# A change to a kernel

A Trainium2 kernel in raw Bass. Each change is traced through the code before it is run; then its result is given, and at the end why.

## The kernel

This version passes the check below. Parts that the changes do not touch are left out, as marked.

~~~python
import math
from contextlib import ExitStack
import numpy as np
import concourse.bass as bass
from concourse import mybir
P = 128
ALU = mybir.AluOpType
ACT = mybir.ActivationFunctionType
F32 = mybir.dt.float32
FR = mybir.dt.float32r
BF16 = mybir.dt.bfloat16
I32 = mybir.dt.int32
# ... lines 13 to 16 left out
class Turn:
    def __init__(self, i, c, u=2):
        self.i, self.c, self.u = i, c, u
    def plus(self, d):
        return Turn(self.i, self.c + d, self.u)
# ... lines 22 to 36 left out
    def n_from(self, first):
        return not isinstance(self.i, int) or self.n >= first
    def within(self, end):
        return not isinstance(self.i, int) or 0 <= self.n < end
def xattn_ffn_kernel(nc, x, ctx_in, pos, Wq, Wkv, Wout, bout, Wg, W1, W2, W3, out):
    B, N, D = x.shape
    CD = ctx_in.shape[2]
    E, H, _ = W1.shape
    TOKENS = B * N
    T = TOKENS // P
    KC = D // P
    HEADS, HD = 32, 8
    RG = 4
    GH = 4
    GW = GH * HD
    TR = 4
    SCALE = float(np.float32(1.0) / np.sqrt(np.float32(HD)))
    H2 = 64
    HP = P + H2
    RC = TOKENS + P
    NBLK = 2 * TOKENS // P + E - 1
    SPARE = E - 1
# ... lines 59 to 65 stand in the diff
    XOWN = 8
    assert N == 64 and P == 2 * N and T % 8 == 0 and CD == P and D == 2 * P
# ... lines 68 to 74 stand in the diff
        def sb(name, shape, dt=F32):
            return es.enter_context(nc.sbuf_tensor(name, shape, dt))
        def sem(name):
            return es.enter_context(nc.semaphore(name))
        ps_s = es.enter_context(nc.psum_tensor("logit_banks", [P, RG * 512], F32))
        ps_qkv = es.enter_context(nc.psum_tensor("qkv_banks", [P, 1024], F32))
        ps_nd = es.enter_context(nc.psum_tensor("bank6", [P, 512], F32))
        ps_tr = es.enter_context(nc.psum_tensor("bank7", [P, 512], F32))
        banks = [ps_s[:, n * 512:(n + 1) * 512] for n in range(RG)] + [ps_qkv[:, 0:512], ps_qkv[:, 512:1024],
# ... lines 84 to 90 left out
        xres = sb("xres", [P, T, D])
        late_x = xres[:, XOWN:T, :].rearrange("p t d -> p (t d)")
        w12b = late_x[:, 0:E * D].rearrange("p (e d) -> p e d", e=E)
        w3_raw = late_x[:, E * D:E * D + KC * E * (HP + H2)].rearrange("p (c e h) -> p c e h", c=KC, e=E)
        exp_i = sb("exp_i", [1, NBLK], I32)
# ... lines 96 to 119 left out
        seen = sb("seen", [P, E], BF16)
        place = sb("place", [P, E])
        place2 = sb("place2", [P, 2, E])
        slots = sb("slots", [P, TR, 2], I32)
        ident = sb("ident", [P, P])
        tri = sb("tri", [P, P], BF16)
        ones_bf = sb("ones_bf", [P, P], BF16)
        mask32 = sb("mask32", [P, 32])
# ... lines 128 to 134 stand in the diff
        iota_ei = sb("iota_ei", [P, E], I32)
        region = sb("region", [P, E])
        region_g = sb("region_g", [P, NG, E])
        gap = sb("gap", [P, T])
        lean = sb("lean", [P, 2])
        half_of = sb("half_of", [P, 1])
        blk_w = sb("blk_w", [P, 8])
        dest_i = sb("dest_i", [P, T, 2], I32)
# ... lines 143 to 152 left out
        RB = 8
        blocks_io = sb("blocks_io", [P, RB * (RW + D)])
        w12a = blocks_io[:, 0:2 * E * D].rearrange("p (w e d) -> p w e d", w=2, e=E)
        xb = blocks_io[:, 0:RB * RW].rearrange("p (n r) -> p n r", r=RW)
        y_sb = blocks_io[:, RB * RW:RB * (RW + D)].rearrange("p (n d) -> p n d", d=D)
# ... lines 158 to 164 left out
        row_i = sb("row_i", [1, NBLK], I32)
# ... lines 166 to 186 left out
        rest_row = sb("rest_row", [P, 1])
        rest_exp = sb("rest_exp", [P, 1])
        rest_i = sb("rest_i", [P, 2], I32)
        kqT_third = sb("kqT_third", [P, 512])
        blk_dest = sb("blk_dest", [P, RB], I32)
        with ExitStack() as startup:
            def first(name, shape):
# ... lines 194 to 199 stand in the diff
        with ExitStack() as attention:
            def early(name, shape):
                return attention.enter_context(nc.sbuf_tensor(name, shape, F32))
            xT = early("xT", [P, TR, 3 * P])
            ropes = early("ropes", [P, 2, 512])
            late = early("late", [P, 6144])
            mid = early("mid", [P, 3072])
# ... lines 207 to 215 left out
        x_hi = sb("x_hi", [P, 2, D], FR)
        x_lo = sb("x_lo", [P, 2, D], FR)
        h_hi = sb("h_hi", [P, 2, 2, P], FR)
        h_lo = sb("h_lo", [P, 2, 2, P], FR)
        gated = sb("gated", [P, 2, HP + H2])
        act_h = xn[:, :, 0:H]
        y_in = sb("y_in", [P, 4, 2, 2, D])
# ... lines 223 to 229 stand in the diff
        w3_twice = sem("w3_twice")
        in_tile = [sem("in_even"), sem("in_odd")]
        pool_const = sem("pool_const")
        pool_step = sem("pool_step")
        dve_const = sem("dve_const")
        dve_step = sem("dve_step")
        rope_tables = sem("rope_tables")
# ... lines 237 to 262 left out
        blk_in = [sem(f"blk_in{n}") for n in range(RB)]
# ... lines 264 to 267 left out
        y_out = [sem(f"y_out{n}") for n in range(RB)]
        dest_done = sem("dest_done")
        gap_done, lean_done = sem("gap_done"), sem("lean_done")
        full_in, rest_in = sem("full_in"), sem("rest_in")
        wg_done, wg_sb = sem("wg_done"), sem("wg_sb")
        y_back = [sem(f"y_back{n}") for n in range(4)]
        half_done, o_done = sem("half_done"), sem("o_done")
        o_stored = [sem(f"o_stored{n}") for n in range(4)]
        N_POOL_CONST, N_DVE_CONST, N_W = 10, 11, 2
# ... lines 277 to 282 stand in the diff
        def weight_copy(n):
            ps = wt_banks[n % 4]
            if n < NW12:
                hi = w12_hi[:, n // KC, n % KC, :]
                return hi, ps[:, 0:2 * H], [(w12_lo[:, n // KC, n % KC, :], ps[:, 0:2 * H], hi)]
            e = n - NW12
            rest = w3_hi[H2:P, e, 1, :]
# ... lines 290 to 293 left out
        def is_first(t, ahead):
            return isinstance(t.i, int) and t.c == -ahead
        def unrolled(t):
            return isinstance(t.i, int)
        JOIN = 7
        def joined(ffn_body, b):
            def do(stage, k):
                if k.within(NBLK):
                    stage(k)
            ffn_body(do, Turn(0, b, RB))
        def tile(n):
            return Turn(0, n, TR)
# ... lines 306 to 308 left out
        def wait_past(eng, semaphore, value):
            if not (isinstance(value, int) and value <= 0):
                eng.wait_ge(semaphore, value)
        def pipeline(body):
            def do(stage, t, *args):
                if t.within(T):
                    stage(t, *args)
            for c in range(-6, T):
                body(do, Turn(0, c, TR))
        def blocks(eng, body, first, after, prepare=None):
            def do(stage, b):
# ... lines 320 to 326 stand in the diff
            return min(g for g in GROUPS if g >= 2 * v + 2)
        def blocks_before(g):
            return min(2 * g + E - 1, NBLK)
# ... lines 330 to 337 stand in the diff
            return [v for v in range(UNITS) if load_at[v] + 4 == c]
        def starts_group(v):
            return v == 0 or group_of(v) != group_of(v - 1)
        def pad_experts(eng, first):
            counts = [eng.alloc_register(f"count{first + n}") for n in range(E // 2)]
            eng.load(counts, cnt_i[0:1, first:first + E // 2])
            for n, reg in enumerate(counts):
                rows = eng.snap(reg, min_val=0, max_val=TOKENS)
                eng.dma_start(routed[bass.ds(rows + (first + n) * RC, P), :], pad_row[:]).then_inc(pad_in, 16)
        def upto(value):
            return min(value, T) if isinstance(value, int) else value
        def upto2(value):
            return min(value, 2 * T) if isinstance(value, int) else value
        @block.sync
        def _(sp):
            def load_tile(t):
                wait_past(sp, xb_done, t.n - 1)
                wait_past(sp, xT_done, t.n - 1)
                sp.dma_start(x_sb[:, t.par, :], x_rows[bass.ds(t.times(P), P), :]).then_inc(in_tile[t.par], 16)
# ... lines 357 to 365 stand in the diff
            def load_ffn(c):
                if c in (-5, -4):
                    half = c + 5
                    some = slice(E // 2 * half, E // 2 * half + E // 2)
                    for w, W in enumerate((W1, W2)):
                        sp.dma_start(w12a[:, w, some], W[some, 0:P, :].rearrange("e h d -> h e d"))\
                            .then_inc(wf12_in[half], 16)
# ... lines 373 to 388 left out
            def body(do, t):
                do(send_max, t.plus(1))
                if t.n_from(-4):
                    do(load_tile, t.plus(6))
                if t.c == 2:
                    sp.wait_ge(pool_const, N_POOL_CONST)
                load_ffn(t.c)
                if t.c == T1 + 9:
                    sp.wait_ge(full_done, 2)
# ... lines 398 to 404 stand in the diff
                wait_past(sp, dest_done, b.n - RB + 1)
                apart(sp)
                row = sp.value_load(row_i[0:1, bass.ds(b.n, 1)], min_val=0, max_val=E * RC + (SPARE - 1) * P)
                sp.dma_start(xb[:, b.slot(RB), :], routed[bass.ds(row, P), :]).then_inc(blk_in[b.slot(RB)], 16)
            def load_results(v):
                if starts_group(v):
# ... lines 411 to 420 stand in the diff
                    .then_inc(o_stored[v % 4], 16)
            sp.wait_ge(full_in, 32)
            for par in range(TR):
                sp.wait_ge(scattered[par], 32 * len(range(par, T1, TR)))
            def move_units(it):
                for v in units_loaded(it):
                    load_results(v)
                for v in units_combined(it - 1):
                    store_unit(v)
            for c in range(NBLK):
                if c == FULL:
# ... lines 432 to 436 left out
                load_block(Turn(0, c, RB))
                if c == 2 * RB:
# ... lines 439 to 441 left out
                if c == FULL - 1:
                    sp.wait_ge(rest_done, 2)
                    sp.dma_start(row_i[0:1, FULL:NBLK], rest_i[FULL:NBLK, 0:1]).then_inc(rest_in, 16)
                    sp.dma_start(exp_i[0:1, FULL:NBLK], rest_i[FULL:NBLK, 1:2]).then_inc(rest_in, 16)
                move_units(c - RB - 1)
            for c in range(NBLK - RB - 1, load_at[-1] + 6):
# ... lines 448 to 451 left out
        def _(pool):
            nc.gpsimd.memset(minus_half[:], -0.5).then_inc(pool_const, 1)
            nc.gpsimd.memset(ident[:], 0.0).then_inc(pool_step, 1)
# ... lines 455 to 457 left out
            pool.wait_ge(pool_step, 4)
            nc.gpsimd.affine_select(out=ident[:], in_=ident[:], compare_op=ALU.not_equal, fill=1.0, base=0,
                                    pattern=[[-1, P]], channel_multiplier=1).then_inc(pool_const, 1)
            nc.gpsimd.affine_select(out=mask32[:], in_=mask32[:], compare_op=ALU.is_ge, fill=0.0, base=0,
                                    pattern=[[-4, 32]], channel_multiplier=1).then_inc(pool_step, 1)
            pool.wait_ge(pool_step, 5)
            nc.gpsimd.affine_select(out=mask32[:], in_=mask32[:], compare_op=ALU.is_ge, fill=0.0, base=3,
# ... lines 465 to 471 stand in the diff
            nc.gpsimd.memset(ones_g[:], 1.0).then_inc(pool_const, 1)
            nc.gpsimd.memset(half_of[:], 0.5).then_inc(pool_const, 1)
            def pair(t):
                j = t.c + 4
                kinds = slice(0 if t.plus(4).within(T) else 1, 2 if t.plus(-2).within(T) else 1)
                if kinds.start == 0:
                    pool.wait_ge(mv1_done, t.n + 5)
                if kinds.stop == 2:
                    pool.wait_ge(mv2_done, t.n - 1)
                nc.gpsimd.tensor_scalar(var_eps[:, j, kinds], mv[:, j, kinds, 1], EPS, None, ALU.add)\
                    .then_inc(eps_done, 1)
                nc.gpsimd.tensor_scalar(negmean[:, j, kinds], mv[:, j, kinds, 0], -1.0, None, ALU.mult)\
# ... lines 484 to 488 left out
                if kinds.start == 0:
                    nc.gpsimd.tensor_tensor(std1[:, j:j + 1], var_eps[:, j, 0:1], rstd[:, j, 0:1], ALU.mult)\
                        .then_inc(std_done, 1)
                if kinds.stop == 2:
                    pool.wait_ge(negmean_done, j + 1)
                    nc.gpsimd.tensor_tensor(bias[:, j, 1:2], negmean[:, j, 1:2], rstd[:, j, 1:2], ALU.mult)\
                        .then_inc(bias_done, 1)
            def normalise_x(t):
                pool.wait_ge(negmean_done, t.n + 1)
                wait_past(pool, xT_done, t.n - 1)
                nc.gpsimd.tensor_scalar(xn[:, t.par, :], x_sb[:, t.par, :], negmean[:, t.n, 0:1],
                                        rstd[:, t.n, 0:1], ALU.add, ALU.mult).then_inc(xn_done, 1)
            def add_bias(t):
# ... lines 502 to 504 left out
                nc.gpsimd.tensor_tensor(xres[:, bass.ds(t.n, 1), :].rearrange("p a d -> p (a d)"),
                                        x_sb[:, t.par, :], bout_sb[:], ALU.add).then_inc(xb_done, 1)
            def mask_keys(t):
                pool.wait_ge(kqT_sb, t.n + 1)
                wait_past(pool, s_done, t.n)
                for c in range(KC):
                    nc.gpsimd.tensor_tensor(
                        km[:, c], kqT(t)[:, KC + c].rearrange("p (b k) -> p b k", b=2).unsqueeze(2).broadcast_to(
                            [P, 2, GH, N]),
                        mask[:].unsqueeze(1).unsqueeze(3).broadcast_to([P, 2, GH, N]), ALU.mult).then_inc(km_done, 1)
# ... lines 515 to 521 left out
            def rotate(t):
                pool.wait_ge(rope_done, t.n + 1)
                wait_past(pool, kqT_done, t.n)
                nc.gpsimd.tensor_tensor(rot, rope_a[:], rope_b, ALU.add).then_inc(rot_done, 1)
# ... lines 526 to 535 left out
            def take_dest(b):
                pool.wait_ge(blk_in[b.slot(RB)], b.round(RB) * 16 + 16)
                wait_past(pool, y_out[b.slot(RB)], b.round(RB) * 16)
                apart(pool)
                nc.gpsimd.tensor_copy(blk_dest[:, b.slot(RB):b.slot(RB) + 1], xb[:, b.slot(RB), D:D + 1])
                nc.gpsimd.tensor_copy(blk_w[:, b.slot(RB):b.slot(RB) + 1], xb[:, b.slot(RB), D + 1:RW])\
                    .then_inc(dest_done, 1)
            def store_block(b):
# ... lines 544 to 546 left out
                nc.gpsimd.indirect_dma_start(
                    results[:, :], bass.IndirectOffsetOnAxis(ap=blk_dest[:, b.slot(RB):b.slot(RB) + 1], axis=0),
                    y_sb[:, b.slot(RB), :], None, bounds_check=2 * TOKENS - 1, oob_is_err=False)\
                    .then_inc(y_out[b.slot(RB)], 16)
# ... lines 551 to 566 left out
        def _(dve):
# ... lines 568 to 575 left out
            def rope(t):
                dve.wait_ge(qk_done, t.n + 1)
                if is_first(t, 0):
                    dve.wait_ge(rope_tables, 4)
                wait_past(dve, v_sb, t.n - 1)
                wait_past(dve, rot_done, t.n)
                cos = cos_t[:, t.n, :]
                qk = ps_qkv[:].rearrange("p (x f) -> p x f", x=2)[:, :, 0:D]
                V.tensor_tensor(rope_a[:].rearrange("p (x s c) -> p x s c", x=2, c=4),
                                qk.rearrange("p x (s c) -> p x s c", c=4),
                                cos.unsqueeze(1).unsqueeze(1).broadcast_to([P, 2, D // 4, 4]), ALU.mult)
                for i in range(2):
                    sn = sin_t[:, t.n, i, :]
                    o = rope_b.rearrange("p (x s i h c) -> p x s i h c", x=2, s=2 * RG, i=2, c=4)[:, :, :, i]
                    q = qk.rearrange("p x (s i h c) -> p x s i h c", s=2 * RG, i=2, c=4)[:, :, :, 1 - i]
                    for x in range(2):
                        ins = V.tensor_tensor(
                            o[:, x], q[:, x],
                            sn.unsqueeze(1).unsqueeze(1).broadcast_to([P, 2 * RG, GH, 4]), ALU.mult)
                ins.then_inc(rope_done, 1)
            def keep_gate(t):
                dve.wait_ge(std_done, t.n + 1)
                dve.wait_ge(gate_w_sb, 2)
                V.scalar_tensor_tensor(gate_x[:, t.slot(TR + 1), :], ps_a, std1[:, t.n:t.n + 1], gate_b[:],
                                       ALU.mult, ALU.add).then_inc(gate_x_done, 1)
# ... lines 601 to 610 left out
            def normalise_attn(t):
                dve.wait_ge(rden_done, t.n + 1)
                wait_past(dve, out_done, t.n)
                V.tensor_tensor(attnT[:], ps_nd[:, 0:D], rden[:], ALU.mult).then_inc(norm_done, 1)
            def row(t):
                return xres[:, bass.ds(t.n, 1), :].rearrange("p a d -> p (a d)")
            def residual(t):
                dve.wait_ge(out_done, t.n + 1)
                dve.wait_ge(xb_done, t.n + 1)
                V.tensor_tensor(row(t), ps_nd[:, 0:D], row(t), ALU.add).then_inc(x1_done, 1)
            def scores(t):
                dve.wait_ge(gate_x_done, t.n + 1)
                V.tensor_tensor(gate_s[:], ps_nd[:, D:D + E], gate_x[:, t.slot(TR + 1), :], ALU.add)\
# ... lines 624 to 644 left out
            def join_choices(t):
                dve.wait_ge(route_step, t.times(4, 3))
                wait_past(dve, rank_done, t.n)
                V.tensor_tensor(chosen[:], onehot[:, 0, :], onehot[:, 1, :], ALU.add).then_inc(top_done, 1)
            def place_tokens(t):
                dve.wait_ge(rank_done, t.n + 1)
                wait_past(dve, chosen_done, t.n)
                if t.n in GROUPS:
                    V.tensor_copy(cnts[:, GROUPS.index(t.n)], ps_half)
                V.tensor_tensor(place[:], rank_of(t), region[:], ALU.add).then_inc(rank_read, 1)
                V.tensor_tensor(seen[:], seen[:], chosen[:], ALU.add).then_inc(chosen_done, 1)
            def select_places(t):
                dve.wait_ge(rank_read, t.n + 1)
                V.tensor_tensor(place2[:], onehot[:], place[:].unsqueeze(1).broadcast_to([P, 2, E]), ALU.mult)\
                    .then_inc(route_step, 1)
            def set_slots(t):
                dve.wait_ge(route_step, t.times(4, 4))
                wait_past(dve, scattered[t.slot(TR)], t.round(TR) * 32)
                with nc.allow_low_precision(reason="sums of one row number and zeros"):
                    V.tensor_reduce(slots[:, t.slot(TR), :], place2[:], AX_X, ALU.add).then_inc(slot_done, 1)
            steps = [0]
            def step(ins):
                steps[0] += 1
                ins.then_inc(dve_step, 1)
                dve.wait_ge(dve_step, steps[0])
# ... lines 670 to 674 left out
            step(V.memset(ones_pair[:], 0.0))
# ... lines 676 to 679 left out
            dve.wait_ge(pool_const, N_POOL_CONST)
            V.tensor_reduce(mask[:], mask32[:].rearrange("p (a h) -> p h a", h=GH), AX_X, ALU.add)\
                .then_inc(dve_const, 1)
            step(V.tensor_copy(iota_e[:], iota_ei[:]))
            V.tensor_scalar(region[:], iota_e[:], float(RC), None, ALU.mult).then_inc(dve_const, 1)
            V.tensor_scalar(region_g[:], iota_e[:].unsqueeze(1).broadcast_to([P, NG, E]), float(RC), None, ALU.mult)\
                .then_inc(dve_const, 1)
            V.tensor_copy(jcol[:], jcol_i[:]).then_inc(dve_const, 1)
            V.tensor_copy(dest[:], dest_i[:]).then_inc(dve_const, 1)
            def prepare():
                dve.wait_ge(wg_in, 16)
                step(V.tensor_reduce(wg_sum[:], wg_raw[:], AX_X, ALU.add))
                step(V.tensor_scalar(wg_mean[:], wg_sum[:], -1.0 / D, None, ALU.mult))
                V.tensor_scalar(wg_c[:], wg_raw[:], wg_mean[:, 0:1], 0.5, ALU.add, ALU.mult).then_inc(wg_centred, 1)
# ... lines 694 to 699 left out
                                .rearrange("p r (y z) m -> p r y z m", y=2),
                                raw.rearrange("p (r y c z m i) -> p r y c z m i", r=RG, y=2, c=2, z=2, i=2)[
                                    :, :, :, c, :, :, i])
                    ins.then_inc(wqk_ready, 1)
                for c in range(KC):
                    by_head(wq_p[:, c, 0:D], wq_raw[:, c])
                by_head(wk_p[:], wkv_raw[:, 0:D])
# ... lines 707 to 715 stand in the diff
                step(V.tensor_scalar(turns[:], turns[:], MAGIC, None, ALU.subtract))
                step(V.scalar_tensor_tensor(af, turns[:], -6.28125, af, ALU.mult, ALU.add))
                step(V.scalar_tensor_tensor(af, turns[:], -(2 * math.pi - 6.28125), af, ALU.mult, ALU.add))
                V.tensor_scalar(af, af, 3.1415925, -3.1415925, ALU.min, ALU.max).then_inc(rope_tables, 1)
            def split_weights(which):
                for n in which:
                    dve.wait_ge(wt_hi, n + 1)
                    for lo, ps, hi in weight_copy(n)[2]:
                        ins = V.tensor_tensor(lo, ps, hi.bitcast(F32), ALU.subtract)
                    ins.then_inc(wt_sb, 1)
            def body(do, t):
# ... lines 727 to 729 left out
                if not is_first(t, 2):
                    do(rope, t.plus(2))
                do(mean_of_x1, t.plus(-2))
                do(keep_gate, t.plus(2))
                if is_first(t, 1):
                    split_weights(range(11, NWT))
                do(peak, t.plus(1))
                do(best_scores, t.plus(-2))
                do(best_experts, t.plus(-2))
                do(mark_choices, t.plus(-2))
                do(join_choices, t.plus(-2))
                do(invert_sums, t.plus(-1))
                do(normalise_attn, t.plus(-1))
                do(place_tokens, t.plus(-2))
                do(select_places, t.plus(-2))
# ... lines 745 to 757 stand in the diff
                tabs[0] += 1
                ins.then_inc(tab_step, 1)
                dve.wait_ge(tab_step, tabs[0])
            def whole(into, count, shift):
                tab(V.tensor_scalar(into, count, 1.0 / P, shift, ALU.mult, ALU.add))
                tab(V.tensor_scalar(into, into, MAGIC, None, ALU.add))
                tab(V.tensor_scalar(into, into, MAGIC, None, ALU.subtract))
            DOWN, UP = -0.5 + 0.5 / P, (P - 1) / P - 0.5 + 0.5 / P
            def full_blocks(step):
                ends = full_end[:, 1:E + 1]
                if step == 0:
# ... lines 769 to 771 left out
                if step == 1:
                    tab(V.tensor_tensor_scan(ends, ones_g[:, 0:E], half_down[:], 0.0, ALU.mult, ALU.add))
                    tab(V.tensor_scalar(ends, ends, float(FULL), None, ALU.min))
                    tab(V.tensor_tensor(full_cnt[:], ends, full_end[:, 0:E], ALU.subtract))
                    tab(V.tensor_scalar(full_skip[:], full_cnt[:], -float(P), float(RC), ALU.mult, ALU.add))
                if step == 2:
                    tab(V.tensor_scalar(full_past[:], ends, jcol[:, 0:1], None, ALU.is_le))
                    tab(V.tensor_tensor(full_jump[:], full_past[:], full_skip[:], ALU.mult))
                if step == 3:
                    tab(V.tensor_reduce(full_row[:], full_jump[:], AX_X, ALU.add))
                    V.scalar_tensor_tensor(full_i[:, 0:1], jcol[:], float(P), full_row[:], ALU.mult, ALU.add)\
                        .then_inc(full_done, 1)
                if step == 4:
                    tab(V.tensor_reduce(full_exp[:], full_past[:], AX_X, ALU.add))
                    V.tensor_scalar(full_i[:, 1:2], full_exp[:], float(E - 1), None, ALU.min).then_inc(full_done, 1)
            def rest_blocks(step):
                flat = "p g e -> p (g e)"
                if step == 0:
# ... lines 790 to 792 left out
                if step == 1:
                    V.scalar_tensor_tensor(seg_from[:, 0:NG * E], prior[:].rearrange(flat), float(P),
                                           region_g[:].rearrange(flat), ALU.mult, ALU.add)
                    V.memset(seg_from[:, NG * E:NG * E + 1], float(E * RC))
                    tab(V.tensor_tensor(seg_cnt[:], ups[:].rearrange(flat), prior[:].rearrange(flat), ALU.subtract))
                    tab(V.tensor_tensor_scan(seg_end[:], ones_g[:], seg_cnt[:], float(FULL), ALU.mult, ALU.add))
                    tab(V.tensor_tensor(seg_skip[:], seg_from[:, 1:NG * E + 1], seg_from[:, 0:NG * E], ALU.subtract))
                if step == 2:
                    tab(V.scalar_tensor_tensor(seg_skip[:], seg_cnt[:], -float(P), seg_skip[:], ALU.mult, ALU.add))
                    V.tensor_scalar(rest_base[:], seg_from[:, 0:1], -float(P * FULL), None, ALU.add)
                    tab(V.tensor_scalar(seg_past[:], seg_end[:], jcol[:, 0:1], None, ALU.is_le))
                    tab(V.tensor_tensor(seg_jump[:], seg_past[:], seg_skip[:], ALU.mult))
                if step == 3:
                    tab(V.tensor_reduce(rest_row[:], seg_jump[:], AX_X, ALU.add))
                    tab(V.scalar_tensor_tensor(rest_row[:], jcol[:], float(P), rest_row[:], ALU.mult, ALU.add))
                    V.tensor_tensor(rest_i[:, 0:1], rest_row[:], rest_base[:], ALU.add).then_inc(rest_done, 1)
                    V.tensor_reduce(rest_exp[:], seg_past[:], AX_X, ALU.add)
                    tab(V.tensor_reduce(seg_over[:], seg_past[:].rearrange("p (g e) -> p g e", e=E)[:, :, E - 1], AX_X,
                                        ALU.add))
                    V.scalar_tensor_tensor(rest_i[:, 1:2], seg_over[:], -float(E), rest_exp[:], ALU.mult, ALU.add)\
# ... lines 813 to 818 left out
            def gate(b):
                dve.wait_ge(silu_done, b.n + 1)
                wait_past(dve, hT_done, b.n - 1)
                V.tensor_tensor(gated[:, b.par, 0:H], act_h[:, b.par, :], ps_h[b.par][:, H:2 * H], ALU.mult)
                V.tensor_tensor(gated[:, b.par, HP:HP + H - P], act_h[:, b.par, P:H], ps_h[b.par][:, H + P:2 * H],
                                ALU.mult).then_inc(gated_done, 1)
            def split_hT(b):
                dve.wait_ge(hT_hi, b.n + 1)
                V.tensor_tensor(h_lo[:, b.par].rearrange("p c t -> p (c t)"), ps_hT[b.par][:, 0:2 * P],
                                h_hi[:, b.par].rearrange("p c t -> p (c t)").bitcast(F32), ALU.subtract).then_inc(hT_sb, 1)
            def split_xbT(b):
                dve.wait_ge(bT_hi, b.n + 1)
# ... lines 831 to 842 stand in the diff
                do(split_xbT, b.plus(2))
                if b.c == JOIN:
                    take_counts()
                rest_blocks(b.c - JOIN - 1)
                for v in units_combined(b.c):
                    combine(v)
            def route(t):
# ... lines 850 to 861 left out
            split_xbT(Turn(0, 0, RB))
            split_xbT(Turn(0, 1, RB))
# ... lines 864 to 881 left out
            for v in range(UNITS):
                if load_at[v] + 4 > NBLK:
                    combine(v)
        @block.scalar
        def _(act):
# ... lines 887 to 922 left out
            def normalise_x1(t):
                act.wait_ge(bias_done, t.n + 1)
                wait_past(act, scattered[t.slot(TR)], t.round(TR) * 32)
                row = xres[:, bass.ds(t.n, 1), :].rearrange("p a d -> p (a d)")
# ... lines 927 to 931 left out
            def set_shares(t):
# ... lines 933 to 948 left out
            def sines():
                act.wait_ge(rope_tables, 1)
                af = ang[:].rearrange("p a t c h -> p a t (c h)")
                S.activation(sin_t[:, :, 0, :], af[:, 0], ACT.Sin, scale=-1.0).then_inc(rope_tables, 1)
                S.activation(sin_t[:, :, 1, :], af[:, 0], ACT.Sin).then_inc(rope_tables, 1)
                S.activation(cos_t[:], af[:, 1], ACT.Sin).then_inc(rope_tables, 1)
# ... lines 955 to 970 left out
            def body(do, t):
                if is_first(t, 4):
                    copy_wg()
                do(mask_queries, t.plus(1))
                if is_first(t, 1):
                    copy_weights(range(11, NWT))
                do(copy_kqT, t.plus(2))
                do(copy_mT, t.plus(1))
# ... lines 979 to 987 stand in the diff
                    copy_weights(range(0, 2))
                    copy_gate_weights()
                    copy_weights(range(6, 8))
                if is_first(t, 2):
                    copy_weights(range(8, 11))
            pipeline(body)
            def copy_xbT(b):
# ... lines 995 to 1002 left out
            def copy_y(b):
                act.wait_ge(y_done, b.n + 1)
                wait_past(act, y_out[b.slot(RB)], b.round(RB) * 16)
                act.wait_ge(dest_done, b.n + 1)
                S.activation(y_sb[:, b.slot(RB), :], ps_y[b.par][:, 0:D], ACT.Copy,
                             scale=blk_w[:, b.slot(RB):b.slot(RB) + 1]).then_inc(y_copied, 1)
# ... lines 1009 to 1017 left out
            copy_xbT(Turn(0, 0, RB))
            copy_xbT(Turn(0, 1, RB))
            joined(ffn_body, 0)
            normalise_x1(tile(T - 2))
            set_shares(tile(T - 2))
# ... lines 1023 to 1025 left out
            set_shares(tile(T - 1))
# ... lines 1027 to 1030 left out
        def _(pe):
            M = nc.tensor
            def transpose_x(t):
# ... lines 1034 to 1037 left out
                for c in range(KC):
                    M.transpose(ps_tr[:, c * P:(c + 1) * P], xn[:, t.par, c * P:(c + 1) * P], ident[:])
                M.transpose(ps_tr[:, D:D + P], ctx_sb[:, t.par, :], ident[:]).then_inc(xT_done, 1)
            def project_k(t):
# ... lines 1042 to 1044 left out
                M.matmul(ps_k, xT[:, t.slot(TR), D:D + P], wk_p[:], start=True, stop=True)
            def project_q(t):
# ... lines 1047 to 1051 left out
                for c in range(KC):
                    ins = M.matmul(ps_qkv[:, 0:D + E], xT[:, t.slot(TR), c * P:(c + 1) * P], wq_p[:, c, :],
                                   start=(c == 0), stop=(c == KC - 1))
                ins.then_inc(qk_done, 1)
            def project_v(t):
# ... lines 1057 to 1059 left out
                for b in range(2):
                    for c in range(2):
                        ins = M.matmul(ps_v[64 * c:64 * c + 64, b * P:(b + 1) * P],
# ... lines 1063 to 1065 left out
            def transpose_kq(t):
                pe.wait_ge(rot_done, t.n + 1)
                pe.wait_ge(xT_sb, upto(t.n + 2))
                for x in range(4):
                    ins = M.transpose(ps_tr[:, x * P:(x + 1) * P], rot[:, x * P:(x + 1) * P], ident[:])
                ins.then_inc(kqT_done, 1)
            def logits(t):
                pe.wait_ge(km_done, t.times(KC, KC))
                wait_past(pe, exp_done, t.times(2, -2))
                for b in range(2):
                    for c in range(KC):
                        for r in range(RG):
                            rows = slice(32 * r, 32 * r + 32)
                            ins = M.matmul(banks[r][64 * c:64 * c + 64, b * D:(b + 1) * D],
# ... lines 1080 to 1082 left out
            def transpose_max(t):
                pe.wait_ge(max_done, t.times(2, 2))
                wait_past(pe, mT_sb, t.n)
                M.transpose(ps_mT, negmax[:, t.par, :], ident[:]).then_inc(mT_done, 1)
            def shifted_logits(t):
                pe.wait_ge(qm_done, t.n + 1)
                pe.wait_ge(max_done, upto2(t.times(2, 4)))
                for b in range(2):
                    for c in range(KC):
                        for r in range(RG):
                            rows = slice(32 * r, 32 * r + 32)
                            M.matmul(banks[r][64 * c:64 * c + 64, b * D:(b + 1) * D],
# ... lines 1095 to 1098 left out
                for r in range(RG):
                    row = slice(32 * r, 32 * r + 1)
                    for c in range(KC):
                        ins = M.matmul(banks[r][64 * c:64 * c + 64, :], ones_row[row, :],
# ... lines 1103 to 1106 left out
            def attend(t, c):
# ... lines 1108 to 1114 left out
                for b in range(2):
                    for q in range(2):
                        for j in range(4):
                            r, y = 2 * c + j // 2, j % 2
                            M.matmul(ps_nd[32 * j:32 * j + 32, c * P + 64 * b:c * P + 64 * b + 64],
                                     vst[:, t.par, 16 * b + 4 * r + 2 * y + q, :], probs[:, r, b, 2 * y + q, :],
                                     start=(q == 0), stop=(q == 1))
                for q in range(2):
                    for j in range(4):
                        r, y = 2 * c + j // 2, j % 2
                        ins = M.matmul(ps_nd[32 * j:32 * j + 32, D + c * P:D + (c + 1) * P], ones_pair[:, q, :],
                                       probs[:, r, :, 2 * y + q, :], start=(q == 0), stop=(q == 1))
                ins.then_inc(pv_done, 1)
            def project_out(t):
                pe.wait_ge(norm_done, t.n + 1)
                for c in range(KC):
                    ins = M.matmul(ps_nd[:, 0:D + E], attnT[:, c * P:(c + 1) * P], wout_sb[:, c, :],
                                   start=(c == 0), stop=(c == KC - 1))
                ins.then_inc(out_done, 1)
            def rank(t):
# ... lines 1135 to 1139 left out
                if t.n in GROUPS:
                    M.matmul(ps_half, ones_bf[:], seen[:], start=True, stop=True)
                M.matmul(rank_of(t), tri[:], chosen[:], start=True, stop=False)
                M.matmul(rank_of(t), ones_bf[:], seen[:], start=False, stop=True).then_inc(rank_done, 1)
            def transpose_weights(which):
                for n in which:
# ... lines 1146 to 1152 left out
                    if n < NW12:
                        e, c = n // KC, slice(n % KC * P, n % KC * P + P)
                        M.transpose(ps[:, H - H2:3 * H - H2].rearrange("p (w h) -> p w h", w=2)[:, :, 0:H2],
                                    w12b[:, e, c], ident[:])
                        M.transpose(ps[:, 0:P], w12a[:, 0, e, c], ident[:])
                        ins = M.transpose(ps[:, H:H + P], w12a[:, 1, e, c], ident[:])
                    else:
                        e = n - NW12
                        for d in range(KC):
                            M.transpose(ps[:, d * P:(d + 1) * P], w3_raw[:, d, e, 0:P], ident[:])
                            ins = M.transpose(ps[:, D + d * P:D + (d + 1) * P],
# ... lines 1164 to 1169 stand in the diff
                    ins = M.transpose(ps_nd[:, c * E:(c + 1) * E], wg_c[:, c * P:(c + 1) * P], ident[0:E, 0:E])
                ins.then_inc(wg_done, 1)
            def make_gate_weights():
                pe.wait_ge(wg_sb, 1)
                pe.wait_ge(w_in, 16 * N_W)
                for d in range(KC):
                    for f in range(KC):
                        ins = M.transpose(ps_nd[:, d * D + f * P:d * D + (f + 1) * P], wout_sb[:, f, d * P:(d + 1) * P],
                                          ident[:])
# ... lines 1179 to 1181 left out
                for d in range(KC):
                    ins = M.transpose(ps_nd[:, d * P:(d + 1) * P], bout_sb[:, d * P:(d + 1) * P], ident[:])
# ... lines 1184 to 1186 left out
                for f in range(KC):
                    for d in range(KC):
                        M.matmul(ps_nd[:, D + f * E:D + (f + 1) * E], woutT[:, d * D + f * P:d * D + (f + 1) * P],
                                 wq_p[:, d, D:D + E], start=(d == 0), stop=(d == KC - 1))
                for d in range(KC):
                    ins = M.matmul(ps_nd[:, D + 2 * E:D + 3 * E], boutT[:, d * P:(d + 1) * P], wq_p[:, d, D:D + E],
                                   start=(d == 0), stop=(d == KC - 1))
                ins.then_inc(gate_w, 1)
# ... lines 1195 to 1200 stand in the diff
                if is_first(t, 1):
                    transpose_weights(range(8, NWT))
                    pe.wait_ge(wt_sb, NWT)
                do(logits, t.plus(1))
                do(attend, t.plus(-1), 0)
                do(attend, t.plus(-1), 1)
                do(transpose_kq, t.plus(2))
                do(transpose_max, t.plus(1))
                do(shifted_logits, t)
                do(rank, t.plus(-2))
                do(project_k, t.plus(3))
                do(project_v, t.plus(1))
                do(project_out, t.plus(-1))
# ... lines 1214 to 1219 stand in the diff
            pipeline(body)
            def count_all():
                pe.wait_ge(chosen_done, T)
                pe.wait_ge(rank_read, T)
                M.matmul(ps_cnt, ones_bf[:], seen[:], start=True, stop=True).then_inc(cnt_done, 1)
            def transpose_block(b):
                pe.wait_ge(blk_in[b.slot(RB)], b.round(RB) * 16 + 16)
                wait_past(pe, bT_sb, b.n)
                for c in range(KC):
                    ins = M.transpose(ps_tr[:, c * P:(c + 1) * P], xb[:, b.slot(RB), c * P:(c + 1) * P], ident[:])
                ins.then_inc(bT_done, 1)
# ... lines 1231 to 1237 stand in the diff
                first_known[0] = first if isinstance(first, int) else 0
                experts[:] = [pe.snap(r, min_val=0, max_val=E - 1) for r in ahead[:count]]
            def expert_of(b):
                return experts[b.c - first_known[0]]
            def hidden(b):
                e = expert_of(b)
                pe.wait_ge(bT_sb, b.n + 1)
                wait_past(pe, gated_done, b.n - 1)
                parts = [(x, w, c) for c in range(KC) for x, w in ((x_hi, w12_hi), (x_hi, w12_lo), (x_lo, w12_hi))]
                for n, (x, w, c) in enumerate(parts):
                    ins = M.matmul(ps_h[b.par][:, 0:2 * H], x[:, b.par, c * P:(c + 1) * P],
# ... lines 1249 to 1251 left out
            def transpose_hidden(b):
                pe.wait_ge(gated_done, b.n + 1)
                wait_past(pe, hT_sb, b.n - 1)
                M.transpose(ps_hT[b.par][:, 0:P], gated[:, b.par, 0:P], ident[:])
                M.transpose(ps_hT[b.par][:, P:2 * P], gated[:, b.par, P:HP + H2], ident[:]).then_inc(hT_done, 1)
            def result(b):
# ... lines 1258 to 1263 left out
                for n, (h, c, w) in enumerate(parts):
                    ins = M.matmul(ps_y[b.par][:, 0:D], h[:, b.par, c, :], w.rearrange("p a d -> p (a d)"),
# ... lines 1266 to 1275 left out
            transpose_block(Turn(0, 0, RB))
            transpose_block(Turn(0, 1, RB))
# ... lines 1278 to 1296 left out
def kernel(**inputs):
# ... lines 1298 to 1303 left out
    for name in _INS:
        a = _np.ascontiguousarray(inputs[name])
        arrays[f"in_{name}_dram"] = a
        args.append(nc.dram_tensor(f"in_{name}_dram", a.shape, _mybir.dt.from_np(a.dtype), kind="ExternalInput").ap())
    args.append(nc.dram_tensor("out_0_dram", (64, 64, 256), _mybir.dt.float32, kind="ExternalOutput").ap())
    xattn_ffn_kernel(nc, *args)
    r = _run(nc, [arrays], core_ids=[0])
    return r.results[0]["out_0_dram"]
~~~

## The check

Each version is built for the chip and then run in the instruction-level simulator with its race detector on. The run must end, and the outputs must be finite and agree with the reference within bounds. A version can fail by a data race, a semaphore race, a deadlock, NaN or inf, wrong values, a read of memory that it has not written, or a refusal by the build. The simulator fills memory that was never written with NaN and refuses most reads of bytes that still belong to an earlier tile.

## Change 1, to the kernel above

~~~diff
--- before.py
+++ after.py
@@ -59,7 +59,7 @@
     NPAIR = T + 6
     RW = D + 2
     NOWHERE = 1 << 20
-    GROUPS = (14, 18, 22, 26, 28, T)
+    GROUPS = (12, 16, 20, 24, 28, T)
     T1, NG = GROUPS[0], len(GROUPS)
     FULL = 2 * T1 - E + 1
     UNITS = T // 2
@@ -68,7 +68,7 @@
     x_rows = x.rearrange("b n d -> (b n) d")
     ctx_rows = ctx_in.rearrange("b n d -> (b n) d")
     out_rows = out.rearrange("b n d -> (b n) d")
-    pos_rows = pos.rearrange("b n c -> (b n) c").rearrange("(t p) c -> p t c", p=P)
+    pos_rows = pos.rearrange("b n c -> (b n c)").rearrange("(t r) -> t r", t=T)
     routed = nc.dram_tensor("routed_rows", (E * RC + SPARE * P, RW), F32, kind="Internal").ap()
     results = nc.dram_tensor("result_rows", (2 * TOKENS, D), F32, kind="Internal").ap()
     with ExitStack() as es:
@@ -128,7 +128,6 @@
         mask = sb("mask", [P, GH])
         ones_pair = sb("ones_pair", [P, 2, 32])
         bout_sb = sb("bout_sb", [P, D])
-        pos_sb = sb("pos_sb", [P, T, 2])
         cos_t = sb("cos_t", [P, T, 4])
         sin_t = sb("sin_t", [P, T, 2, 4])
         iota_e = sb("iota_e", [P, E])
@@ -194,6 +193,7 @@
                 return startup.enter_context(nc.sbuf_tensor(name, shape, F32))
             wq_raw = first("wq_raw", [P, KC, D])
             wkv_raw = first("wkv_raw", [P, 2 * D])
+            pos_raw = first("pos_raw", [T, 2 * P])
             ang = first("ang", [P, 2, T, 2, 2])
             turns = first("turns", [P, 2 * T * 4])
         xs = sb("xs", [P, TR, 2, RW])
@@ -223,7 +223,7 @@
         o_sb = sb("o_sb", [P, 4, 2, D])
         wqk_in = sem("wqk_in")
         wqk_ready = sem("wqk_ready")
-        pos_in = sem("pos_in")
+        pos_in, pos_T = sem("pos_in"), sem("pos_T")
         w_in = sem("w_in")
         wf12_in = [sem("wf12_first"), sem("wf12_second")]
         wf3_in = sem("wf3_in")
@@ -277,6 +277,7 @@
         NW12 = E * KC
         NWT = NW12 + E
         wt_banks = [banks[0], banks[1], banks[2], banks[3]]
+        ps_pos = banks[3][:, 0:2 * T]
         ps_h, ps_y, ps_hT = banks[0:2], banks[2:4], banks[4:6]
         woutT, boutT = late[:, 0:512], late[:, 512:768]
         y_half = rope_a[:].rearrange("p (a d) -> p a d", a=2)
@@ -320,7 +321,7 @@
                 if b.within(NBLK):
                     stage(b)
             for c in range(first, NBLK + after):
-                if prepare and c > RB and c < NBLK and (c - 2) % RB == 0:
+                if prepare and c > RB and c < NBLK and ((c - 2) % RB == 0 or c == FULL - 1):
                     prepare(c - 2)
                 body(do, Turn(0, c, RB))
         def group_of(v):
@@ -330,8 +331,7 @@
         load_at = []
         for v in range(UNITS):
             ready = blocks_before(group_of(v)) + 6
-            load_at.append(max(ready, load_at[-1] + 2) if load_at else ready)
-        UNDER = sum(1 for at in load_at if at < NBLK)
+            load_at.append(max(ready, load_at[-1] + 2, load_at[0] + 5 * v // 2) if load_at else ready)
         def units_loaded(c):
             return [v for v in range(UNITS) if load_at[v] == c]
         def units_combined(c):
@@ -357,9 +357,9 @@
                 sp.dma_start(ctx_sb[:, t.par, :], ctx_rows[bass.ds(t.times(P), P), :]).then_inc(in_tile[t.par], 16)
             load_tile(Turn(0, 0, TR))
             sp.dma_start(wg_raw[:], Wg).then_inc(wg_in, 16)
+            sp.dma_start(pos_raw[:], pos_rows).then_inc(pos_in, 16)
             sp.dma_start(wq_raw[:], Wq.rearrange("(c p) n -> p c n", p=P)).then_inc(wqk_in, 16)
             sp.dma_start(wkv_raw[:], Wkv).then_inc(wqk_in, 16)
-            sp.dma_start(pos_sb[:], pos_rows).then_inc(pos_in, 16)
             load_tile(Turn(0, 1, TR))
             sp.dma_start(bout_sb[:], bout.rearrange("(a n) -> a n", a=1).broadcast_to([P, D])).then_inc(w_in, 16)
             sp.dma_start(wout_sb[:, :, 0:D], Wout.rearrange("(c p) n -> p c n", p=P)).then_inc(w_in, 16)
@@ -398,7 +398,7 @@
                     sp.dma_start(row_i[0:1, 0:FULL], full_i[0:FULL, 0:1]).then_inc(full_in, 16)
                     sp.dma_start(exp_i[0:1, 0:FULL], full_i[0:FULL, 1:2]).then_inc(full_in, 16)
             pipeline(body)
-            back = results.rearrange("(k r) d -> k r d", k=2)
+            back = results.rearrange("(v p r) d -> v p (r d)", p=P, r=4)
             def load_block(b):
                 wait_past(sp, bT_done, b.n - RB + 1)
                 apart(sp)
@@ -411,10 +411,7 @@
                     for n in range(RB):
                         sp.wait_ge(y_out[n], 16 * len(range(n, blocks_before(group_of(v)), RB)))
                 wait_past(sp, o_done, v - 3)
-                for k in range(2):
-                    sp.dma_start(y_in[:, v % 4, k],
-                                 back[k, v * 2 * P:(v + 1) * 2 * P, :].rearrange("(a p) d -> p a d", p=P))\
-                        .then_inc(y_back[v % 4], 16)
+                sp.dma_start(y_in[:, v % 4].rearrange("p a k d -> p (a k d)"), back[v]).then_inc(y_back[v % 4], 16)
             def store_unit(v):
                 sp.wait_ge(o_done, v + 1)
                 sp.dma_start(out_rows[v * 2 * P:(v + 1) * 2 * P, :].rearrange("(a p) d -> p a d", p=P), o_sb[:, v % 4])\
@@ -465,7 +462,8 @@
                                     pattern=[[4, 32]], channel_multiplier=-1).then_inc(pool_const, 1)
             nc.gpsimd.affine_select(out=tri[:], in_=tri[:], compare_op=ALU.is_gt, fill=0.0, base=0,
                                     pattern=[[1, P]], channel_multiplier=-1).then_inc(pool_const, 1)
-            nc.gpsimd.iota(dest_i[:], [[P, T], [TOKENS, 2]], base=0, channel_multiplier=1).then_inc(pool_const, 1)
+            nc.gpsimd.iota(dest_i[:].rearrange("p (v a) k -> p v a k", a=2), [[4 * P, T // 2], [2, 2], [1, 2]], base=0,
+                           channel_multiplier=4).then_inc(pool_const, 1)
             nc.gpsimd.iota(iota_ei[:], [[1, E]], base=0, channel_multiplier=0).then_inc(pool_const, 1)
             nc.gpsimd.iota(jcol_i[:], [[0, 1]], base=0, channel_multiplier=1).then_inc(pool_const, 1)
             nc.gpsimd.memset(pad_row[:, D:D + 1], float(NOWHERE)).then_inc(pool_const, 1)
@@ -707,9 +705,10 @@
                 V.tensor_copy(wv_p[:].rearrange("p c (y x) -> p y c x", x=2 * HD),
                               wkv_raw[:, D:2 * D].rearrange("p (y c x) -> p y c x", c=2, x=2 * HD))\
                     .then_inc(wqk_ready, 1)
-                dve.wait_ge(pos_in, 16)
-                step(V.tensor_copy(ang[:, 0, :, :, 0], pos_sb[:]))
-                step(V.tensor_scalar(ang[:, 0, :, :, 1], pos_sb[:], 10000.0 ** -0.5, None, ALU.mult))
+                dve.wait_ge(pos_T, 1)
+                step(V.tensor_copy(ang[:, 0, :, :, 0], ps_pos.rearrange("p (c t) -> p t c", c=2)))
+                step(V.tensor_scalar(ang[:, 0, :, :, 1], ps_pos.rearrange("p (c t) -> p t c", c=2), 10000.0 ** -0.5,
+                                     None, ALU.mult))
                 step(V.tensor_scalar(ang[:, 1], ang[:, 0], math.pi / 2, None, ALU.add))
                 af = ang[:].rearrange("p a t c h -> p (a t c h)")
                 step(V.tensor_scalar(turns[:], af, 1 / (2 * math.pi), MAGIC, ALU.mult, ALU.add))
@@ -745,13 +744,15 @@
                 do(set_slots, t.plus(-2))
                 if is_first(t, 2):
                     split_weights(range(8, 11))
+                if is_first(t, 3):
+                    rope(tile(0))
+                    split_weights(range(0, 4))
                 do(stats_of_x, t.plus(5))
                 do(mean_of_x, t.plus(5))
                 if is_first(t, 5):
                     prepare()
                 if is_first(t, 3):
-                    rope(tile(0))
-                    split_weights(range(0, 8))
+                    split_weights(range(4, 8))
                 full_blocks(t.c - T1 - 3)
             tabs = [0]
             def tab(ins):
@@ -831,12 +832,12 @@
                 V.tensor_tensor(x_lo[:, b.par, :], ps_tr[:, 0:D], x_hi[:, b.par, :].bitcast(F32), ALU.subtract).then_inc(bT_sb, 1)
             def combine(v):
                 u = v % 4
-                dve.wait_ge(y_back[u], 32 * (v // 4) + 32)
+                dve.wait_ge(y_back[u], 16 * (v // 4) + 16)
                 wait_past(dve, o_done, v)
-                V.tensor_tensor(y_half, y_in[:, u, 0], xres[:, 2 * v:2 * v + 2, :], ALU.add).then_inc(half_done, 1)
+                V.tensor_tensor(y_half, y_in[:, u, :, 0], xres[:, 2 * v:2 * v + 2, :], ALU.add).then_inc(half_done, 1)
                 wait_past(dve, o_stored[u], 16 * (v // 4))
                 dve.wait_ge(half_done, v + 1)
-                V.tensor_tensor(o_sb[:, u], y_in[:, u, 1], y_half, ALU.add).then_inc(o_done, 1)
+                V.tensor_tensor(o_sb[:, u], y_in[:, u, :, 1], y_half, ALU.add).then_inc(o_done, 1)
             def ffn_body(do, b):
                 do(gate, b)
                 do(split_hT, b.plus(-1))
@@ -979,9 +980,9 @@
                 do(normalise_x1, t.plus(-2))
                 do(exponential, t, 0)
                 do(exponential, t, 1)
-                do(set_shares, t.plus(-2))
                 do(copy_v, t.plus(1))
                 do(copy_xT, t.plus(4))
+                do(set_shares, t.plus(-2))
                 if is_first(t, 4):
                     sines()
                 if is_first(t, 3):
@@ -1164,6 +1165,12 @@
                                               w3_raw[:, d, e, P:HP + H2], ident[:])
                     ins.then_inc(wt_done, 1)
             pe.wait_ge(pool_const, N_POOL_CONST)
+            def transpose_pos():
+                pe.wait_ge(pos_in, 16)
+                for c in range(2):
+                    ins = M.transpose(ps_pos[:, c * T:(c + 1) * T], pos_raw[:].rearrange("t (p c) -> t c p", c=2)[:, c],
+                                      ident[0:T, 0:T])
+                ins.then_inc(pos_T, 1)
             def transpose_wg():
                 pe.wait_ge(wg_centred, 1)
                 for c in range(KC):
@@ -1195,6 +1202,7 @@
             pe.wait_ge(dve_const, N_DVE_CONST)
             def body(do, t):
                 if is_first(t, 4):
+                    transpose_pos()
                     transpose_wg()
                 if is_first(t, 3):
                     pe.wait_ge(wqk_ready, KC + 2)
@@ -1214,6 +1222,7 @@
                 do(project_q, t.plus(3))
                 do(transpose_x, t.plus(4))
                 if is_first(t, 3):
+                    pe.wait_ge(rope_tables, 1)
                     transpose_weights(range(0, 2))
                     make_gate_weights()
                     transpose_weights(range(6, 8))
@@ -1231,7 +1240,7 @@
             ahead = [pe.alloc_register(f"expert{n}") for n in range(RB + 2)]
             experts, first_known = [], [0]
             def load_experts(first):
-                count = min(RB + 2, NBLK - first) if isinstance(first, int) else RB + 2
+                count = min(RB + 2, (FULL if first < FULL - RB else NBLK) - first)
                 if first + count > FULL:
                     pe.wait_ge(rest_in, 32)
                 pe.load(ahead[:count], exp_i[0:1, bass.ds(first, count)])
~~~

### Trace

1. Hunks in order.
 - GROUPS becomes (12,16,20,24,28,T), so T1=12 and FULL changes. NG stays 6.
 - pos_rows becomes a [T, 256] view.
 - pos_sb is dropped. pos_raw [T, 2P] joins the startup stack, and semaphore pos_T is new.
 - ps_pos is banks[3], columns 0:64.
 - The experts' `prepare` gains the trip c == FULL-1.
 - load_at gains a 5v/2 pace, and UNDER is removed.
 - The pos DMA is issued earlier.
 - `back`, the y_in load, the dest_i iota and combine take a new row order and 16 per load.
 - DVE prepare reads ps_pos.
 - DVE rope(0) and split_weights(0..3) move before stats_of_x; 4..7 stay after it.
 - ACT set_shares moves after copy_xT.
 - PE gains transpose_pos and a wait on rope_tables.
 - load_experts gets a new count.

2. Constants. TOKENS=4096, T=32, UNITS=16. The value of E is not printed. `late_x` holds 24*256=6144 floats and needs E*768, which fits E=8 exactly. Taking E=8: NBLK=71, NW12=16, FULL=24-8+1=17. Twelve tiles give 24*128 routed rows, and the sum of floors over 8 experts is at least 24-7=17, so 17 full blocks always exist. cnts[0] comes from `if t.n in GROUPS` at tile 12, where `seen` holds tiles 0..11. The scattered wait is 32*3 per slot, covering the same 12 tiles.

3. Timing of the full table. place_tokens(12) runs at DVE c=14. full_blocks steps 0..4 run at c=15..19. SP waits `full_done, 2` at c=T1+9=21, inside the pipeline's last c=31. It fits.

4. Experts on PE. Does any load touch rest entries too soon?
 - first=8 at c=10: 8 < FULL-RB=9, so count=min(10,9)=9 and entries 8..16 are read. 8+9=17 is not above FULL, so there is no rest wait.
 - c=16=FULL-1: prepare(14), count 10, waits rest_in 32.
 - c=18: first=16. A middle trip, c=26: first=24. The last, c=66: first=64, count 7, entries 64..70.
 - SP sends the rest table in its own c=16 trip, after load_block(16), which needs bT_done and dest_done of 9. DVE's rest_blocks ends at c=11. PE at c≤11 needs blocks up to about 13, already loaded, so the circle does not form.
 - Coverage: before c=10, entries 0..9 serve c=9, so hidden uses at most c. Trips 10..15 find theirs in 8..16, and trip 16 looks back to 14 at the least.
 - SP's DMA writes exp_i[17:71], disjoint from 8..16.
 For E=4, FULL=21; first=16 waits rest_in at c=18 and SP sends it at c=20 after needing bT_done 13. That case closes as well.

5. load_at. load_at[0]=31+6=37, then 39, 42, 44, 47, 49, 52, 54, 57, 59, 62, 64, 69, 71, 77, 79.
 - Unit 0 waits y_out for blocks 0..30, while SP is at c=46.
 - Units 0..11 combine at c≤68. Units 12..15 have load_at+4>71 and fall in the tail loop; no unit is skipped or doubled by the printed tests.
 - SP's tail range ends at 79+5=84, where units_combined(83) stores unit 15.
 - DVE combine(v) at c=load+4 needs SP past load_block(load+9), which needs bT_done and dest_done of load+2. DVE has split xbT(load+5) by then. No circle is visible.
 Any use of UNDER in left-out lines cannot be judged.

6. Result rows. Iota: value = 512v + 2a + k + 4p, where tile 2v+a is token block (a). `back` is "(v p r) d -> v p (r d)" with r=4, so r=2a+k. y_in[:, u] is [a, k, D]; combine takes `y_in[:, u, :, 0]` and `[:, u, :, 1]`, each [P,2,D], against xres[:, 2v:2v+2]. The top value is 7680+508+3=8191, within bounds_check. SP and DVE agree.

7. y_back counts. One DMA gives 16; the wait is 16*(v//4)+16. Could two loads of one slot be in flight? Load v+4 waits o_done ≥ v+1, after combine v, whose wait consumed load v. One at a time.

8. Positions. Flat element t*256+2p+c lands in pos_raw[t, 2p+c]. Transposing `"t (p c) -> t c p"[:, c]` gives ps_pos[p, c*32+t], with K=32 and identity ident[0:32,0:32]. DVE reads "p (c t) -> p t c" as [P,32,2], matching ang[:,0,:,:,0]. PE writing PSUM and DVE reading one PSUM input are legal. Each transpose starts its own write, and nothing accumulates.

9. Order on bank 3. `pe.wait_ge(pos_in, 16)` guards the SBUF read, and ident is guarded by pool_const. The pos_T increment sits on the last transpose; the Trainium skill, on TensorE, states that matmuls complete in program order, so it covers both. What is the next PE write into bank 3? Weights n=3 and 7 use banks[n%4], all at c=-3 behind `pe.wait_ge(rope_tables, 1)`. DVE raises that after the stepped ps_pos reads. ACT's sines also increment rope_tables, but only after waiting for 1, so the first is always DVE's. rope's view of ps_qkv puts q and k in banks 4 and 5, not 3; the ps_k definition itself is left out.

10. Does DVE in prepare (c=-5) stall against PE? transpose_pos at PE c=-4 waits only on a DMA. transpose_wg waits wg_centred, which DVE raises before pos_T. PE's c=-3 rope_tables wait needs DVE only to finish prepare. Clear.

11. Startup overlay. wq_raw 2048 + wkv_raw 2048 + pos_raw 1024 + ang 1024 + turns 1024 = 7168 bytes. xs, allocated next, is 4*2*258*4=8256 bytes and covers all of it. Its rows are filled from normalise_x1(0) at c=2, behind bias_done, which follows PE's transposes and DVE's tables through the attention chain. Slot 3 now meets turns, last read in prepare. pos_sb leaves 256 bytes of persistent space.

12. DVE move. rope(0) needs project_q(0) and the tables. split 0..3 needs wt_hi 4. Do these need stats_of_x(2), now later? PE's c=-3 transpose_x(1) needs mv1_done 2, given at DVE c=-4. Pool's pair at c=-3 asks exactly 2. Weights 0..7 belong to experts 0..3, whose w12a load is issued at c=-5. Transpose n=4 needs split 0, and n=7 needs split 3, both still before stats. No visible need for stats(2).

13. ACT move. copy_v and copy_xT wait on PE, and PE's printed stages do not wait on shares: rank(t-2) follows join_choices, which waits route_step increments from DVE. The pool body's order between its scatter and normalise_x is left out; a circle could exist there, and no printed line shows one.

14. Forecast. No printed line yields a fault. The riskiest new access is the DVE read of ps_pos in bank 3, closed by pos_T before it and the rope_tables wait after it. The remaining doubt is the moved set_shares and unseen lines. The expected result is a pass.

Verdict before the run: it passes the check (chance of passing: 80 in 100).

### Result

The version passed the check. It also gave the right result on a Trainium2 chip.

## Why change 1 passed

A near version deadlocked:

~~~text
DeadlockException: Deadlock detected!
simulate(): machine quiescent with 5 timeline(s) still parked — deadlock:
  Core 0: ACT waits for PE, PE waits for SP, SP waits for DVE, DVE waits for ACT.
  Core 0: ACT is stuck at I-7568 (EventSemaphore, just before kernel.py:1013): h_done (Sem194) is 10 and must be >= 11. PE I-13659 (Matmult, kernel.py:1257) would add 1, but comes 12 instructions after I-13615, where PE is stuck; 60 more instructions would add to it.
  Core 0: PE is stuck at I-13615 (TensorLoad, kernel.py:1246): rest_in (Sem213) is 0 and must be >= 32. SP I-763 (DMACopy, kernel.py:441) would add 16, but SP is stuck at it; 1 more instruction would add to it.
[cut]
~~~

From that version to this one:

~~~diff
--- before.py
+++ after.py
@@ -322,5 +322,5 @@
                     stage(b)
             for c in range(first, NBLK + after):
-                if prepare and c > RB and c < NBLK and (c - 2) % RB == 0:
+                if prepare and c > RB and c < NBLK and ((c - 2) % RB == 0 or c == FULL - 1):
                     prepare(c - 2)
                 body(do, Turn(0, c, RB))
@@ -1241,5 +1241,5 @@
             experts, first_known = [], [0]
             def load_experts(first):
-                count = min(RB + 2, NBLK - first) if isinstance(first, int) else RB + 2
+                count = min(RB + 2, (FULL if first < FULL - RB else NBLK) - first)
                 if first + count > FULL:
                     pe.wait_ge(rest_in, 32)
~~~

The risk sits where `GROUPS` moves T1 from 14 to 12. With E=8, `FULL = 2 * T1 - E + 1` falls from 21 to 17. At c=10 the experts' `prepare` calls `load_experts(8)`.

In the near version `count` is min(10, 63)=10, and 8+10=18 exceeds 17, so PE waits for `rest_in` 32 at c=10. That is the message: PE parked at I-13615 with rest_in 0, and ACT waiting for h_done 11, which is hidden(10). SP is parked at I-763, the copy behind `sp.wait_ge(rest_done, 2)`. DVE waits for ACT, likely in gate(10), whose wait is `silu_done`. Its `rest_blocks(b.c - JOIN - 1)` reaches step 3, which raises `rest_done`, only at c=11. The circle is closed. At FULL=21 the same load gave 18 ≤ 21 and asked for no rest table, which protected the earlier kernel.

Here `(FULL if first < FULL - RB else NBLK) - first` gives 9 for first=8, since 8 < 9. The load reads entries 8..16 and takes no rest wait. Those entries end at block 16, so `c == FULL - 1` adds a load from 14 at c=16. It may wait for `rest_in`, because DVE can reach c=11 by then. The rule comes from the code; the message confirms the circle.

The trace in hindsight. The forecast was right. Step 4 decided it: it recounted `load_experts(8)` as 9 entries with no rest wait, placed the first rest wait at c=16, and set DVE's step 3 at c=11 before it. The near run shows exactly that circle when the count is 10. Step 14 named the bank 3 read as the riskiest access and not this one, though step 4 had closed it. E=8 was inferred; the stop at h_done 10 agrees with FULL=17. Steps 9 and 13 leaned on left-out lines: where `ps_k` lies, where weight 3 is transposed, and the Pool order around set_shares. The pass shows no fault there on the schedules run.

To carry over. When a change lowers the boundary between an early table and a late one, recount each fixed-size look-ahead load that can cross it, and check that the late table's producer can finish without the consumer that now waits. If the load is cut short, check that another follows before its entries run out.
